# A change to a kernel

A Trainium2 kernel in Tile for eight cores. Each change is traced through the code before it is run; then its result is given, and at the end why.

## The inputs

From the reference program:

~~~python
kernel_name = 'mk_flamingo_gated_d1_seqx_r4_e72141'
~~~

The reference program's inputs, by name, type and shape, before any split over the cores:

~~~text
x: bfloat16 [8, 512, 256]
ctx_512: bfloat16 [8, 1601, 128]
g_xattn: bfloat16 [1]
g_ffn: bfloat16 [1]
L0_xattn_Wk: bfloat16 [256, 256]
L0_xattn_bk: bfloat16 [256]
L0_xattn_Wq: bfloat16 [256, 256]
L0_xattn_bq: bfloat16 [256]
L0_xattn_Wv: bfloat16 [256, 256]
L0_xattn_bv: bfloat16 [256]
L0_xattn_Wck: bfloat16 [128, 256]
L0_xattn_bck: bfloat16 [256]
L0_xattn_Wcq: bfloat16 [256, 256]
L0_xattn_bcq: bfloat16 [256]
L0_xattn_Wcv: bfloat16 [128, 256]
L0_xattn_bcv: bfloat16 [256]
L0_xattn_Wp: bfloat16 [256, 256]
L0_xattn_bp: bfloat16 [256]
L0_ffn_router_W: bfloat16 [2, 256, 6]
L0_ffn_router_b: bfloat16 [2, 6]
L0_ffn_gate_bias: bfloat16 [2, 6]
L0_ffn_exp_Wup: bfloat16 [6, 256, 256]
L0_ffn_exp_bup: bfloat16 [6, 256]
L0_ffn_exp_Wg: bfloat16 [6, 256, 256]
L0_ffn_exp_bg: bfloat16 [6, 256]
L0_ffn_exp_Wdown: bfloat16 [6, 256, 256]
L0_ffn_exp_bdown: bfloat16 [6, 256]
L0_ffn_share_Wup: bfloat16 [256, 512]
L0_ffn_share_bup: bfloat16 [512]
L0_ffn_share_Wg: bfloat16 [256, 256]
L0_ffn_share_bg: bfloat16 [256]
L0_ffn_share_Wdown: bfloat16 [256, 256]
L0_ffn_share_bdown: bfloat16 [256]
L0_ffn_norm_w: bfloat16 [2, 256]
~~~

## The kernel

This version passes the check below. Parts that the changes do not touch are left out, as marked.

~~~python
import concourse.bass as bass
from concourse import mybir
BF = mybir.dt.bfloat16
F32 = mybir.dt.float32
I32 = mybir.dt.int32
H16 = mybir.dt.float16
F32R = mybir.dt.float32r
AF = mybir.ActivationFunctionType
OP = mybir.AluOpType
AX = mybir.AxisListType
PSUM = bass.MemoryType.PSUM
T = 512
NK = 1601
NKT = 13
SAFE2 = (60.0 / 0.25) ** 2
H = 16
E = 6
def input_shard_spec():
    b = ("core_a", "core_b", "hbm")
    return {"x": (b, None, None), "ctx_512": (b, None, None)}
def kernel(tc, ins, outs):
    nc = tc.nc
    out = outs[0]
    ctxs = []
    def pool(**kw):
        c = tc.tile_pool(**kw)
        p = c.__enter__()
        ctxs.append(c)
        return p
    cst = pool(name="cst", bufs=1)
    wrk = pool(name="wrk", bufs=2)
    pp = pool(name="pp", bufs=5)
    ps_a = pool(name="ps_a", bufs=2, space=PSUM)
    ps_m = pool(name="ps_m", bufs=2, space=PSUM)
    ps_s_ctx = tc.tile_pool(name="ps_s", bufs=2, space=PSUM)
    ps_s = ps_s_ctx.__enter__()
    def mm_tile(shape, dt=F32):
        return ps_m.tile(shape, dt, name="mm", tag="mm")
    ident = cst.tile([128, 128], BF, name="ident")
# ... lines 40 to 42 left out
    rows1 = cst.tile([8, 128], BF, name="rows1")
    ctx_sb = cst.tile([128, NKT, 128], BF, name="ctx_sb")
    nc.vector.memset(ctx_sb[:, 12, :], 0.0)
    identh = cst.tile([128, 128], H16, name="identh")
# ... lines 47 to 49 left out
    ones_r = cst.tile([1, 128], H16, name="ones_r")
    nc.vector.memset(ones_r[:], 1.0)
    zfull = cst.tile([128, 512], BF, name="zfull")
    nc.gpsimd.memset(zfull[:], 0.0)
    zrow = cst.tile([1, 512], BF, name="zrow")
    nc.vector.memset(zrow[:], 0.0)
    blk = cst.tile([128, 8], F32, name="blk")
    nc.vector.tensor_reduce(blk[:], ident[:].rearrange("p (a b) -> p a b", b=16), op=OP.add, axis=AX.X)
    blkw = cst.tile([128, 216], BF, name="blkw")
    nc.gpsimd.memset(blkw[:], 0.0)
    ones32 = cst.tile([32, 128], BF, name="ones32")
    nc.vector.memset(ones32[:], 1.0)
    x_sb = cst.tile([128, 4, 256], BF, name="x_sb")
# ... lines 63 to 65 left out
    def load_w(name, rows=256, cols=256, eng=None):
        t = cst.tile([128, rows // 128, cols], BF, name="w_" + name)
        (eng or nc.sync).dma_start(out=t[:], in_=ins[name][:, :].rearrange("(c p) n -> p c n", p=128))
        return t
# ... lines 70 to 84 left out
    rows2 = cst.tile([34, 128], BF, name="rows2")
# ... lines 86 to 92 left out
    bprow = cst.tile([1, 256], BF, name="bprow")
    ld(out=bprow[:], in_=ins["L0_xattn_bp"][:].unsqueeze(0))
    bdn = cst.tile([8, 256], BF, name="bdn")
# ... lines 96 to 98 left out
    gts = cst.tile([128, 2], BF, name="gts")
    ld(out=gts[:, 0:1], in_=ins["g_xattn"][:].partition_broadcast(128))
    ld(out=gts[:, 1:2], in_=ins["g_ffn"][:].partition_broadcast(128))
    rbb = cst.tile([128, 2, 2, 6], BF, name="rbb")
    ld(out=rbb[:, :, 0, :], in_=ins["L0_ffn_router_b"][:, :].partition_broadcast(128))
    ld(out=rbb[:, :, 1, :], in_=ins["L0_ffn_gate_bias"][:, :].partition_broadcast(128))
    nwb = cst.tile([128, 2, 256], BF, name="nwb")
    ld(out=nwb[:], in_=ins["L0_ffn_norm_w"][:, :].partition_broadcast(128))
    rw = cst.tile([128, 2, 2, 6], BF, name="rw")
    ld(out=rw[:], in_=ins["L0_ffn_router_W"][:, :, :].rearrange("j (c p) e -> p j c e", p=128))
    pt = mm_tile([128, 16], BF)
    nc.tensor.transpose(pt[:, 0:8], rows1[:], ident[0:8, 0:8])
    bqk = cst.tile([128, 8], F32, name="bqk")
    nc.vector.tensor_copy(bqk[:], pt[:, 0:8])
    mhalf = cst.tile([128, 2], F32, name="mhalf")
    nc.gpsimd.memset(mhalf[:], -0.5)
    def rsqrt(dst, src, n, tag):
# ... lines 116 to 118 left out
        hb = wrk.tile([128, n], F32, name="rs_h", tag="rs_h" + tag)
        nc.vector.tensor_scalar(hb[:], src, -0.5, None, op0=OP.mult)
        i = wrk.tile([128, n], I32, name="rs_i", tag="rs_i" + tag)
# ... lines 122 to 124 left out
        for it in range(2):
            t = wrk.tile([128, n], F32, name="rs_t", tag="rs_t" + tag)
            nc.vector.tensor_tensor(t[:], y, y, op=OP.mult)
            nc.vector.tensor_tensor(t[:], t[:], hb[:], op=OP.mult)
            o = dst if it == 1 else wrk.tile([128, n], F32, name="rs_y", tag="rs_y" + tag)[:]
            nc.vector.scalar_tensor_tensor(o, t[:], 1.5, y, op0=OP.add, op1=OP.mult)
            y = o
    def layernorm(dsts, srcs, tag, zero=None):
        n = len(srcs)
        mv = wrk.tile([128, n, 2], F32, name="ln_mv", tag="ln_mv" + tag)
        for i in range(n):
            st = wrk.tile([128, 6], F32, name="ln_st", tag="ln_st")
            nc.vector.bn_stats(st[:], srcs[i])
            nc.vector.bn_aggr(mv[:, i, :], st[:])
        ve = wrk.tile([128, n], F32, name="ln_ve", tag="ln_ve" + tag)
# ... lines 140 to 143 left out
        r = wrk.tile([128, n], F32, name="ln_r", tag="ln_r" + tag)
# ... lines 145 to 147 left out
    xn = cst.tile([128, 4, 256], H16, name="xn")
    xnT = cst.tile([128, 2, T], H16, name="xnT")
    def ln_half(ch, eng):
        ts = range(2 * ch, 2 * ch + 2)
        layernorm([xn[:, t, :] for t in ts], [x_sb[:, t, :] for t in ts], "a")
        ptx = mm_tile([128, 2, 256], H16)
        for c in range(2):
            for u, t in enumerate(ts):
                nc.tensor.transpose(ptx[:, c, 128 * u:128 * u + 128], xn[:, t, 128 * c:128 * c + 128], identh[:])
        eng(xnT[:, :, 256 * ch:256 * ch + 256], ptx[:])
    ctxT = cst.tile([128, NKT * 128], BF, name="ctxT")
    def ctx_t(q, eng):
        n = 4 if q < 3 else 1
        ptx = mm_tile([128, 512], BF)
        for t in range(n):
            nc.tensor.transpose(ptx[:, 128 * t:128 * t + 128], ctx_sb[:, 4 * q + t, :], ident[:])
        eng(ctxT[:, 512 * q:512 * q + 128 * n], ptx[:, 0:128 * n])
    ctx_t(0, nc.scalar.copy)
    ln_half(0, nc.vector.tensor_copy)
    identf = cst.tile([128, 128], F32, name="identf")
    nc.gpsimd.tensor_copy(identf[:], identh[:])
    nc.gpsimd.tensor_copy(blkw[:, 104:112], blk[:])
    def vec_bias(dst, src, col):
        nc.vector.tensor_scalar(dst, src, bqk[:, col:col + 1], None, op0=OP.add)
    def act_bias(dst, src, col):
        nc.scalar.activation(dst, src, AF.Identity, bias=bqk[:, col:col + 1])
    qz = {k: [cst.tile([128, 2, 8, 256], H16, name=f"qz{k}{G}", tag=f"qz{k}{G}") for G in range(2)] for k in "sc"}
    kT = {"s": [cst.tile([128, T], H16, name=f"kT{G}") for G in range(2)],
          "c": [cst.tile([128, NKT * 128], H16, name=f"ckT{G}") for G in range(2)]}
    for G in range(2):
        nc.gpsimd.memset(kT["c"][G][:, NK:], 0.0)
    vS = cst.tile([128, 4, H, 17], H16, name="vS")
    vC = cst.tile([128, NKT, H, 17], H16, name="vC")
    nc.gpsimd.memset(vS[:, :, :, 16], 1.0)
    nc.gpsimd.memset(vC[:, :, :, 16], 1.0)
    qraw = {k: [cst.tile([128, T], H16, name=f"q{k}{G}") for G in range(2)] for k in "sc"}
    def proj_x(w, G, ch, bi, dst, evac=None):
        p = mm_tile([128, 256])
        for c in range(2):
            nc.tensor.matmul(p[:], w[:, c, 128 * G:128 * G + 128], xnT[:, c, 256 * ch:256 * ch + 256],
                             start=(c == 0), stop=(c == 1))
        (evac or vec_bias)(dst[:, 256 * ch:256 * ch + 256], p[:], bi + G)
    def proj_q(kind, G, ch, evac=None):
        w, bi = (wq, 0) if kind == "s" else (wcq, 2)
        proj_x(w, G, ch, bi, qraw[kind][G], evac)
    def mask_q(kind, G, ch, heads):
        for h in heads:
            nc.vector.tensor_scalar(qz[kind][G][:, ch, h, :], qraw[kind][G][:, 256 * ch:256 * ch + 256],
                                    blk[:, h:h + 1], None, op0=OP.mult)
    def proj_k(G, ch, evac=None):
        proj_x(wk, G, ch, 4, kT["s"][G], evac)
    def proj_ck(G, q, evac=None):
        n = 512 if q < 3 else NK - 1536
        p = mm_tile([128, 512])
        nc.tensor.matmul(p[:, 0:n], wck[:, 0, 128 * G:128 * G + 128], ctxT[:, 512 * q:512 * q + n], start=True, stop=True)
        (evac or vec_bias)(kT["c"][G][:, 512 * q:512 * q + n], p[:, 0:n], 6 + G)
    def proj_vs(ch):
        t = 2 * ch
        p = mm_tile([128, 2, 256])
        for u in range(2):
            for c in range(2):
                nc.tensor.matmul(p[:, u, :], xnT[:, c, 128 * (t + u):128 * (t + u) + 128], wv[:, c, :],
                                 start=(c == 0), stop=(c == 1))
        nc.vector.tensor_copy(vS[:, t:t + 2, :, 0:16], p[:].rearrange("p t (h d) -> p t h d", d=16))
    def proj_vc(t):
        m = min(2, NKT - t)
        p = mm_tile([128, 2, 256])
        for u in range(m):
            nc.tensor.matmul(p[:, u, :], ctxT[:, 128 * (t + u):128 * (t + u) + 128], wcv[:, 0, :], start=True, stop=True)
        nc.vector.tensor_copy(vC[:, t:t + m, :, 0:16], p[:, 0:m, :].rearrange("p t (h d) -> p t h d", d=16))
# ... lines 218 to 232 left out
    def need_pv(kind, kt):
        if kind == "c" and kt % 2 == 0:
            proj_vc(kt)
        elif kind == "s" and kt == 0:
            proj_vs(0)
    flag_i = cst.tile([1, 1], I32, name="flag_i")
    flag_v = []
    def phase_a_fill():
# ... lines 241 to 270 left out
        yield
        pieces = [qraw["s"][0][:], qraw["s"][1][:], qraw["c"][0][:], qraw["c"][1][:], kT["s"][0][:], kT["s"][1][:]]
        for q in range(4):
            n = 512 if q < 3 else NK - 1536
            for G in range(2):
                pieces.append(kT["c"][G][:, 512 * q:512 * q + n])
        npc = len(pieces)
        pn = mm_tile([8 * npc, 512])
        sqs = {}
        masks = [(k, G, hs) for k in "cs" for G in range(2) for hs in (range(4), range(4, 8))]
        for i in range(npc + 2):
            if i < npc:
                sq = wrk.tile([128, 512], BF, name="sq", tag="sq", bufs=3)
                n = pieces[i].shape[-1]
                nc.vector.tensor_tensor(sq[:, 0:n], pieces[i], pieces[i], op=OP.mult)
                sqs[i] = (sq, n)
            if i < len(masks):
                mask_q(masks[i][0], masks[i][1], 1, masks[i][2])
            if i >= 2:
                sq, n = sqs.pop(i - 2)
                o = 8 * (i - 2)
                nc.tensor.matmul(pn[:, 0:n], blkw[:, 104 - o:104 - o + 8 * npc], sq[:, 0:n], start=(i == 2),
                                 stop=(i == npc + 1), skip_group_check=True)
            yield
        nm = wrk.tile([8 * npc, 1], F32, name="nm", tag="nm", bufs=1)
        nc.vector.tensor_reduce(nm[:], pn[:], op=OP.max, axis=AX.X)
        yield
        yield
        p = mm_tile([1, 8 * npc])
        nc.tensor.matmul(p[:], nm[:], identf[0:8 * npc, 0:8 * npc], start=True, stop=True)
        yield
        row = wrk.tile([1, 14, 8], F32, name="nrow", tag="nrow", bufs=1)
        nc.vector.tensor_copy(row[:, 0:npc, :].rearrange("p a b -> p (a b)"), p[:])
        for i in (8, 10, 12):
            nc.vector.tensor_tensor(row[:, 6:8, :], row[:, 6:8, :], row[:, i:i + 2, :], op=OP.max)
        nc.vector.tensor_tensor(row[:, 0:4, :], row[:, 0:4, :], row[:, 4:8, :], op=OP.mult)
        f1 = wrk.tile([1, 2], BF, name="f1", tag="f1", bufs=1)
        f2 = wrk.tile([1, 1], F32, name="f2", tag="f2", bufs=1)
        nc.vector.tensor_reduce(f2[:], row[:, 0:4, :], op=OP.max, axis=AX.XY)
        nc.vector.tensor_scalar(f2[:], f2[:], SAFE2, None, op0=OP.is_le)
        nc.vector.tensor_scalar(f1[:, 0:1], f2[:], -1.0, 1.0, op0=OP.mult, op1=OP.add)
        nc.vector.tensor_copy(flag_i[:], f1[:, 0:1])
        yield
        yield
        yield
        ET = mybir.EngineType
        with tc.manual_schedule(engines={ET.PE, ET.DVE, ET.Activation}):
            flag_v.append(nc.values_load(flag_i[0:1, 0:1], min_val=0, max_val=1))
            nc.vector.tensor_copy(rwf[:], rw[:])
            nc.scalar.activation(bfh[:], bff[:], AF.Copy, scale=0.5)
        yield
    bff = cst.tile([128, 34], F32, name="bff")
    bfh = cst.tile([128, 34], F32, name="bfh")
    brow = cst.tile([1, 256], H16, name="brow")
    tg = cst.tile([128, 2], F32, name="tg")
    rwf = cst.tile([128, 2, 2, 6], F32R, name="rwf")
    def ffn_prep():
        pt = mm_tile([128, 64], BF)
        nc.tensor.transpose(pt[:, 0:34], rows2[:], ident[0:34, 0:34])
        nc.vector.tensor_copy(bff[:], pt[:, 0:34])
        nc.scalar.activation(tg[:], gts[:], AF.Tanh)
        yield
        bvs = cst.tile([128, 2], H16, name="bvs")
        nc.vector.tensor_tensor(bvs[:], bff[:, 30:32], bff[:, 32:34], op=OP.add)
        pb = mm_tile([1, 256])
        for c in range(2):
            nc.tensor.matmul(pb[:], bvs[:, c:c + 1], wp[:, c, :], start=(c == 0), stop=(c == 1))
        nc.vector.tensor_tensor(brow[:], pb[:], bprow[:], op=OP.add)
        yield
    def tile_r(name, cols=256):
        return cst.tile([128, 2, cols], F32R, name="w_" + name)
    def load_r(t, name, e=None):
        src = ins[name][:, :] if e is None else ins[name][e, :, :]
        nc.gpsimd.tensor_copy(t[0:1, 0, 0:1], kT["c"][0][0:1, 0:1])
        nc.gpsimd.dma_start(out=t[:], in_=src.rearrange("(c p) n -> p c n", p=128))
    swup = tile_r("swup", 512)
    swg = tile_r("swg")
    swd = tile_r("swd")
    swdh = tile_r("swdh")
    ew = {}
    for n in ("Wup", "Wg", "Wdown"):
        ew[n] = [cst.tile([128, 2, 256], F32R, name=f"e{n}{e}") for e in range(E)]
    sel = cst.tile([8, 8, 128], H16, name="sel")
    def weight_loads():
        load_r(swup, "L0_ffn_share_Wup")
        yield
        load_r(swg, "L0_ffn_share_Wg")
        yield
        load_r(swd, "L0_ffn_share_Wdown")
        yield
        for e in range(E):
            for n in ("Wup", "Wg", "Wdown"):
                load_r(ew[n][e], "L0_ffn_exp_" + n, e)
                yield
            if e == 0:
                nc.gpsimd.tensor_scalar(swdh[:], swd[:].bitcast(F32), 0.5, None, op0=OP.mult)
                nc.gpsimd.memset(sel[:], 0.0)
                nc.gpsimd.affine_select(out=sel[:], in_=sel[:], compare_op=OP.not_equal, fill=1.0, base=0,
                                        pattern=[[-1, 8], [0, 128]], channel_multiplier=1)
                yield
    every = cst.tile([128, 8, 512], BF, name="every")
    def attention(chs, ys, mT=None, first=False, last_acc=None, deferred=None):
        W, nt = 256, 2
        items = []
        for ch in chs:
# ... lines 376 to 381 left out
            for g in range(4):
                for bi, b in enumerate(blocks):
                    items.append((ch, g, bi == 0, bi == len(blocks) - 1, *b))
        n0 = 15
        scs, accs = {}, {}
        def scores(i):
            ch, g, b0, b1, kind, kt, qs, w = items[i]
            q0 = 256 * ch
            G, hb = g // 2, 4 * (g % 2)
            sc = ps_s.tile([128, 4, 256], F32, name="sc", tag="sc")
            kk = kT[kind][G][:, 128 * kt:128 * kt + 128]
            qq = qz[kind][G][:, ch, :, qs - q0:qs - q0 + w]
            if mT is None:
                for j in range(0, 4, 2):
                    nc.tensor.matmul(sc[:, j:j + 2, 0:w], kk, qq[:, hb + j:hb + j + 2, :], start=True, stop=True)
            else:
                for j in range(4):
                    r = 16 * (kind == "c") + 4 * g + j
                    mrow = wrk.tile([32, 256], BF, name="mrow", tag="mrow")
                    nc.vector.tensor_scalar(mrow[:, 0:w], mT[:, qs:qs + w], identf[0:32, r:r + 1], None, op0=OP.mult)
                    nc.tensor.matmul(sc[:, j, 0:w], kk, qq[:, hb + j, :], start=True, stop=False)
                    nc.tensor.matmul(sc[:, j, 0:w], ones32[:], mrow[:, 0:w], start=False, stop=True)
            scs[i] = sc
        def exps(i):
            ch, g, b0, b1, kind, kt, qs, w = items[i]
            q0 = 256 * ch
            sc = scs.pop(i)
            p = pp.tile([128, 4, 256], BF, name="p", tag="p")
            nc.scalar.activation(p[:, :, 0:w], sc[:, :, 0:w], AF.Exp, scale=0.25)
            if kind == "s" and kt * 128 >= q0:
                nc.gpsimd.affine_select(out=p[:, :, 0:128], in_=p[:, :, 0:128],
                                        pattern=[[0, 4], [1, 128]], base=0, channel_multiplier=-1,
                                        compare_op=OP.is_ge, fill=0.0)
            return p
        def pv(i, p):
            ch, g, b0, b1, kind, kt, qs, w = items[i]
            q0 = 256 * ch
            if b0 and last_acc is not None and g == 3:
                accs[ch, g] = last_acc
            elif b0:
                at = ps_a.tile([128, 512], F32, name="acc", tag="acc")
# ... lines 423 to 425 left out
            if b0:
                nc.tensor.matmul(at[:, 0:ncol], zrow[:, 0:128], zrow[:, 0:ncol],
                                 start=True, stop=False, skip_group_check=True)
            acc = at[:, 0:ncol].rearrange("p (a b c d) -> p a b c d", a=nt, b=2, c=4)
            rows = 65 if (kind == "c" and kt == 12) else 128
            v = vS if kind == "s" else vC
            for j in range(4):
                for u in range(w // 128):
                    qt = (qs - q0) // 128 + u
                    nc.tensor.matmul(acc[:, qt, 0 if kind == "s" else 1, j, :],
                                     p[0:rows, j, 128 * u:128 * u + 128],
                                     v[0:rows, kt, 4 * g + j, :],
                                     start=False, stop=False, skip_group_check=True)
            y = ys[ch]
            def finish():
                rc = wrk.tile([128, nt * 8], F32, name="rc", tag="rc")
                af = acc.rearrange("p a b c d -> p (a b c) d")
                with tc.high_priority():
                    nc.vector.reciprocal(rc[:], af[:, :, 16])
                ym = wrk.tile([128, nt, 2, 64], F32, name="ym", tag="ym")
                with tc.high_priority():
                    nc.vector.tensor_tensor(ym[:].rearrange("p a b (c d) -> p (a b c) d", d=16), af[:, :, 0:16],
                                            rc[:].unsqueeze(2).to_broadcast([128, nt * 8, 16]), op=OP.mult)
                nc.gpsimd.tensor_tensor(y[:, :, 64 * g:64 * g + 64], ym[:, :, 0, :], ym[:, :, 1, :], op=OP.add)
            if b1:
# ... lines 451 to 455 left out
        def prep(fn, i):
            if first and 0 <= i < n0:
                fn(items[i][4], items[i][5])
# ... lines 459 to 464 left out
        for i in range(len(items)):
# ... lines 466 to 473 left out
            yield
        pv(len(items) - 1, last)
    def row_max():
        mT = cst.tile([32, T], BF, name="mT")
        for qt in range(4):
            m = wrk.tile([128, 32], F32, name="mx", tag="mx", bufs=1)
            for h in range(16):
                G = h // 8
                lq = {k: qz[k][G][:, qt // 2, h % 8, 128 * (qt % 2):128 * (qt % 2) + 128] for k in "sc"}
                n = 128 * qt + 128
                sc = ps_s.tile([128, 4, 256], F32, name="sc", tag="sc")
                s1 = sc[:].rearrange("p a b -> p (a b)")
                nc.tensor.matmul(s1[:, 0:n], lq["s"], kT["s"][G][:, 0:n], start=True, stop=True)
                st = wrk.tile([128, 512], F32, name="mst", tag="yz", bufs=1)
                nc.vector.tensor_copy(st[:, 0:n], s1[:, 0:n])
                nc.gpsimd.affine_select(out=st[:, n - 128:n], in_=st[:, n - 128:n], pattern=[[-1, 128]], base=0,
                                        channel_multiplier=1, compare_op=OP.is_ge, fill=-3.0e38)
                nc.vector.tensor_reduce(m[:, h:h + 1], st[:, 0:n], op=OP.max, axis=AX.X)
                mc = wrk.tile([128, 4], F32, name="mxc", tag="mxc")
                for q in range(4):
                    nq = 512 if q < 3 else NK - 1536
                    if q % 2 == 0:
                        sc = ps_s.tile([128, 4, 256], F32, name="sc", tag="sc")
                        s1 = sc[:].rearrange("p a b -> p (a b)")
                    o = 512 * (q % 2)
                    nc.tensor.matmul(s1[:, o:o + nq], lq["c"], kT["c"][G][:, 512 * q:512 * q + nq], start=True, stop=True)
                    nc.vector.tensor_reduce(mc[:, q:q + 1], s1[:, o:o + nq], op=OP.max, axis=AX.X)
                nc.vector.tensor_reduce(m[:, 16 + h:17 + h], mc[:], op=OP.max, axis=AX.X)
            mb = wrk.tile([128, 32], BF, name="mxb", tag="mxb", bufs=1)
            nc.vector.tensor_scalar(mb[:], m[:], -1.0, None, op0=OP.mult)
            pm = mm_tile([32, 128], BF)
            nc.tensor.transpose(pm[:], mb[:], ident[:])
            nc.vector.tensor_copy(mT[:, 128 * qt:128 * qt + 128], pm[:])
        return mT
    def attn_post(q0, y, res, tail, zero=None):
        W, nt = 256, 2
        yT = wrk.tile([128, 2, W], H16, name="yT", tag="yT")
        pty = mm_tile([128, 2, W], H16)
        for u in range(nt):
            for c in range(2):
# ... lines 514 to 517 left out
        x1 = wrk.tile([128, nt, 256], F32, name="x1", tag="x1")
        for u in range(nt):
            po = mm_tile([128, 256])
            for c in range(2):
                nc.tensor.matmul(po[:], yT[:, c, 128 * u:128 * u + 128], wp[:, c, :], start=(c == 0), stop=False)
            nc.tensor.matmul(po[:], ones_r[:], brow[:], start=False, stop=True)
            nc.vector.scalar_tensor_tensor(x1[:, u, :], po[:], tg[:, 0:1], x_sb[:, q0 // 128 + u, :],
                                           op0=OP.mult, op1=OP.add)
        yield
        xf = wrk.tile([128, nt, 256], F32, name="xf", tag="xf")
        layernorm([xf[:, u, :] for u in range(nt)], [x1[:, u, :] for u in range(nt)], "b" if tail else "m", zero)
        res.append((x1, xf))
        for _ in range(4):
            yield
    def to_T(xf, W):
        nt = W // 128
        xfT = wrk.tile([128, 2, W], F32R, name="xfT", tag="xfT", bufs=1)
        xfR = wrk.tile([128, 2, W], F32R, name="xfR", tag="xfR", bufs=1)
        ptx = mm_tile([128, 2, W])
        for u in range(nt):
            for c in range(2):
                nc.tensor.transpose(ptx[:, c, 128 * u:128 * u + 128], xf[:, u, 128 * c:128 * c + 128], identf[:])
        nc.vector.tensor_copy(xfR[:], ptx[:])
        nc.vector.tensor_tensor(xfT[:], ptx[:], xfR[:].bitcast(F32), op=OP.subtract)
        return xfT, xfR
    def ffn(x1, xf, q0, W, ob, tail, gate_tile=None):
        nt = W // 128
        for j in range(2):
            hbs, hws, pgts, avs = {}, {}, {}, {}
            wT = wrk.tile([8, W], H16, name="wT", tag="wT")
            wB = wrk.tile([128, E, W], H16, name="wB", tag="wB", bufs=1)
            wb = wrk.tile([128, nt, 8], H16, name="wb", tag="wb")
            z = ps_a.tile([128, nt, 256], F32, name="z", tag="acc")
            nc.tensor.matmul(z[:].rearrange("p a b -> p (a b)"), zrow[:, 0:128], zrow[:, 0:nt * 256],
                             start=True, stop=False, skip_group_check=True)
            if tail:
                for _ in range(8 if j == 0 else 6):
                    nc.tensor.matmul(z[:].rearrange("p a b -> p (a b)"), zfull[:, 0:128], zfull[:], start=False, stop=False,
                                     skip_group_check=True)
            xfT, xfR = to_T(xf, W)
            yield
            yield
            yield
            def router():
                pg = mm_tile([128, nt, 8])
                for u in range(nt):
                    for i in range(4):
                        xs, c = (xfR, xfT)[i // 2], i % 2
                        nc.tensor.matmul(pg[:, u, 0:6], xs[:, c, 128 * u:128 * u + 128], rwf[:, j, c, :],
                                         start=(i == 0), stop=(i == 3))
                gb = wrk.tile([128, nt, 2, 8], F32, name="gb", tag="gb")
                nc.vector.memset(gb[:, :, :, 6:8], -1e30)
                nc.vector.tensor_tensor(gb[:, :, 0, 0:6], pg[:, :, 0:6],
                                        rbb[:, j, 0, :].unsqueeze(1).to_broadcast([128, nt, 6]), op=OP.add)
                nc.vector.tensor_tensor(gb[:, :, 1, 0:6], gb[:, :, 0, 0:6],
                                        rbb[:, j, 1, :].unsqueeze(1).to_broadcast([128, nt, 6]), op=OP.add)
                m8 = wrk.tile([128, nt, 8], F32, name="m8", tag="m8")
                selw = wrk.tile([128, nt, 6], F32, name="selw", tag="selw")
                gm = wrk.tile([128, nt, 6], F32, name="gm", tag="gm")
                sm = wrk.tile([128, nt], F32, name="sm", tag="sm")
                for u in range(nt):
                    nc.vector.max(m8[:, u, :], gb[:, u, 1, :])
                for u in range(nt):
                    nc.vector.tensor_scalar(selw[:, u, :], gb[:, u, 1, 0:6], m8[:, u, 1:2], 0.5, op0=OP.is_ge, op1=OP.mult)
                nc.vector.tensor_tensor(gm[:], selw[:], gb[:, :, 0, 0:6], op=OP.mult)
                nc.vector.tensor_reduce(sm[:], gm[:], op=OP.add, axis=AX.X)
                nc.vector.tensor_tensor(gm[:], gb[:, :, 0, 0:6], sm[:].unsqueeze(2).to_broadcast([128, nt, 6]), op=OP.subtract)
                nc.scalar.activation(gm[:], gm[:], AF.Tanh)
                nc.vector.scalar_tensor_tensor(wb[:, :, 0:6], gm[:], 1.0, selw[:], op0=OP.add, op1=OP.mult)
                nc.vector.memset(wb[:, :, 6:8], 1.0)
            def router_t():
                ptw = mm_tile([8, W], H16)
                for u in range(nt):
                    nc.tensor.transpose(ptw[:, 128 * u:128 * u + 128], wb[:, u, :], identh[:])
                nc.vector.tensor_copy(wT[:], ptw[:])
            def spread(e):
                pw = mm_tile([128, 2, W])
                for u in range(2):
                    nc.tensor.matmul(pw[:, u, :], sel[:, e + u, :], wT[:], start=True, stop=True)
                if tail:
                    nc.scalar.copy(wB[:, e:e + 2, :], pw[:])
                else:
                    nc.vector.tensor_scalar(wB[:, e:e + 2, :], pw[:], 0.5, None, op0=OP.mult)
            def bias_down():
                for u in range(nt):
                    nc.tensor.matmul(z[:, u, :], wT[:, 128 * u:128 * u + 128], bdn[:], start=False, stop=False,
                                     skip_group_check=True)
            def wsel(e):
                if e < E:
                    return (lambda hc, ic: ew["Wup"][e][:, hc, 128 * ic:128 * ic + 128],
                            lambda ic, jc: ew["Wg"][e][:, ic, 128 * jc:128 * jc + 128],
                            lambda ic: ew["Wdown"][e][:, ic, :], 2 * e, 12 + 2 * e)
                q = e - E
                return (lambda hc, ic: swup[:, hc, 256 * q + 128 * ic:256 * q + 128 * ic + 128],
                        lambda ic, jc: swg[:, ic, 128 * jc:128 * jc + 128],
                        lambda ic: (swd if tail else swdh)[:, ic, :], 24 + 2 * q, 28)
            def up_(e):
                up, gw, dn, bu, bg = wsel(e)
                ph = mm_tile([128, 2, W])[:]
                for ic in range(2):
                    for hc in range(2):
                        nc.tensor.matmul(ph[:, ic, :], up(hc, ic), xfR[:, hc, :], start=(hc == 0), stop=(hc == 1))
                hb = wrk.tile([128, 2, W], F32R, name="hb", tag="hb", bufs=4)
                for ic in range(2):
                    if tail and (e >= E or ic == 1):
                        nc.scalar.activation(hb[:, ic, :], ph[:, ic, :], AF.Identity, bias=bff[:, bu + ic:bu + ic + 1])
                    else:
                        nc.vector.tensor_scalar(hb[:, ic, :], ph[:, ic, :], bff[:, bu + ic:bu + ic + 1], None, op0=OP.add)
                hbs[e] = hb
            def hw_(e):
                hb = hbs[e]
                hw = (pp.tile([128, 2, W], F32, name="hw", tag="p") if tail else
                      wrk.tile([128, 2, W], F32, name="gh", tag="gh", bufs=2))
                nc.gpsimd.tensor_tensor(hw[:], hb[:].bitcast(F32), wB[:, e, :].unsqueeze(1).to_broadcast([128, 2, W]),
                                        op=OP.mult)
                hws[e] = hw
            def gate_(e):
                up, gw, dn, bu, bg = wsel(e)
                hb = hbs.pop(e)
                pgt = gate_tile() if tail else mm_tile([128, 2, W])[:]
                for jc in range(2):
                    for ic in range(2):
                        nc.tensor.matmul(pgt[:, jc, :], gw(ic, jc), hb[:, ic, :], start=(ic == 0), stop=(ic == 1))
                sg = (pp.tile([128, 2, W], F32, name="sgt", tag="p") if tail else
                      wrk.tile([128, 2, W], F32, name="sg", tag="sg", bufs=2))
                av = wrk.tile([128, 2, W], F32R, name="av", tag="av", bufs=3)
                if tail:
                    for jc in range(2):
                        nc.scalar.activation(sg[:, jc, :], pgt[:, jc, :], AF.Silu, bias=bff[:, bg + jc:bg + jc + 1])
                    nc.vector.tensor_tensor(av[:], sg[:], hws.pop(e)[:] if e < E else hb[:].bitcast(F32), op=OP.mult)
                else:
                    hw = hws.pop(e) if e < E else wrk.tile([128, 2, W], F32, name="gh", tag="gh", bufs=2)
                    hsrc = hw[:] if e < E else hb[:].bitcast(F32)
                    for jc in range(2):
                        nc.scalar.activation(sg[:, jc, :], pgt[:, jc, :], AF.Tanh, bias=bfh[:, bg + jc:bg + jc + 1], scale=0.5)
                        nc.vector.scalar_tensor_tensor(hw[:, jc, :], pgt[:, jc, :], bff[:, bg + jc:bg + jc + 1],
                                                       hsrc[:, jc, :], op0=OP.add, op1=OP.mult)
                    nc.vector.scalar_tensor_tensor(av[:], sg[:], 1.0, hw[:], op0=OP.add, op1=OP.mult)
                avs[e] = av
            def down_(e):
                up, gw, dn, bu, bg = wsel(e)
                av = avs.pop(e)
                for u in range(nt):
                    for ic in range(2):
                        nc.tensor.matmul(z[:, u, :], av[:, ic, 128 * u:128 * u + 128], dn(ic), start=False,
                                         stop=False, skip_group_check=True)
            plan = ("U6 U7 R G6 G7 U0 D6 W D7 P0 H0 P2 U1 H1 P4 G0 U2 H2 G1 U3 H3 D0 G2 U4 H4 D1 G3 U5 H5 D2 G4 D3 G5 D4 B D5" if tail else
                    "U6 R - G6 U7 - - G7 - W P0 D6 U0 H0 P2 - U1 H1 D7 G0 P4 U2 H2 G1 - U3 H3 D0 G2 - U4 H4 D1 G3 - U5 H5 D2 G4 - D3 G5 - B D4 - - - D5")
            zb = z[:].rearrange("p a b -> p (a b)")
            def warm_():
                nc.tensor.matmul(zb, zfull[:, 0:128], zfull[:], start=False, stop=False, skip_group_check=True)
            for op in plan.split():
                n = int(op[1:]) if len(op) > 1 else 0
                {"U": lambda: up_(n), "G": lambda: gate_(n), "D": lambda: down_(n), "R": router, "W": router_t,
                 "P": lambda: spread(n), "B": bias_down, "X": warm_, "H": lambda: hw_(n), "-": lambda: None}[op[0]]()
                if op[0] != "H":
                    yield
            yz = wrk.tile([128, nt, 256], F32, name="yz", tag="yz", bufs=1)
            mv = wrk.tile([128, nt, 2], F32, name="rm_mv", tag="rm_mv")
            for u in range(nt):
                nc.vector.tensor_tensor(yz[:, u, :], z[:, u, :], xf[:, u, :], op=OP.add)
                st = wrk.tile([128, 6], F32, name="rm_st", tag="rm_st")
                nc.vector.bn_stats(st[:], yz[:, u, :])
                nc.vector.bn_aggr(mv[:, u, :], st[:])
            ms = wrk.tile([128, nt], F32, name="ms", tag="ms")
            nc.vector.tensor_tensor(ms[:], mv[:, :, 0], mv[:, :, 0], op=OP.mult)
            nc.vector.scalar_tensor_tensor(ms[:], ms[:], 1e-6, mv[:, :, 1], op0=OP.add, op1=OP.add)
            r = wrk.tile([128, nt], F32, name="rm_r", tag="rm_r")
            rsqrt(r[:], ms[:], nt, "c" if tail else "m")
            xf = wrk.tile([128, nt, 256], F32, name="xf2", tag=f"xf2{j}", bufs=1)
            for u in range(nt):
                nc.vector.scalar_tensor_tensor(xf[:, u, :], yz[:, u, :], r[:, u:u + 1], nwb[:, j, :],
                                               op0=OP.mult, op1=OP.mult)
            for _ in range(7):
                yield
        for u in range(nt):
            nc.vector.scalar_tensor_tensor(ob[:, 256 * u:256 * u + 256], xf[:, u, :], tg[:, 1:2], x1[:, u, :],
                                           op0=OP.mult, op1=OP.add)
    def gather(ob, q0, W):
        nt = W // 128
        ev = (cst.tile([128, 8, 512], BF, name="every0", tag="qzc0") if q0 == 0 else every)[:]
        with tc.collective(replica_groups=[list(range(8))], shared_outs=[ev], sems=1) as cc:
            (recv,) = cc.sems
            cc.remote_dma_broadcast_einops(ev, ob[:], remote_sem=recv, repeat="R p f -> S p R f")
            cc.wait_inc(recv, 16, acquire=[ev])
        for b in range(8):
            nc.sync.dma_start(out=out[b, q0:q0 + W, :].rearrange("(u p) c -> p u c", p=128),
                              in_=ev[:, b, :].rearrange("p (u c) -> p u c", c=256))
    def weave(main, *fills):
        fills = [[g, ratio, -ratio * start] for g, ratio, start in fills]
        for _ in main:
            for f in fills:
                if f[0] is None:
                    continue
                f[2] += f[1]
                while f[2] >= 1.0 and f[0] is not None:
                    f[2] -= 1.0
                    try:
                        next(f[0])
                    except StopIteration:
                        f[0] = None
        for f in fills:
            if f[0] is not None:
                for _ in f[0]:
                    pass
    def chain(*gs):
        for g in gs:
            yield from g
    r = []
    obs = [cst.tile([128, 512], BF, name=f"ob{i}") for i in range(2)]
    y0 = cst.tile([128, 2, 256], H16, name="y0")
    y1 = cst.tile([128, 2, 256], H16, name="y1")
    def post_ffn():
        yield
        yield from attn_post(0, y0, r, False)
        yield from ffn(r[0][0], r[0][1], 0, 256, obs[0], False)
    PE, POOL = mybir.EngineType.PE, mybir.EngineType.Pool
    fin = []
    ys = [y0, y1]
    with tc.manual_schedule(engines={PE}):
        weave(attention([0, 1], ys, first=True, deferred=fin), (ffn_prep(), 0.2, 30), (phase_a_fill(), 0.8, 6),
              (weight_loads(), 0.6, 3), (post_ffn(), 1.8, 61))
    with tc.If(flag_v[0] > 0, preferred_fallthrough_block=True):
        mT = row_max()
        for _ in attention([0], ys, mT):
            pass
        rs = []
        for _ in attn_post(0, y0, rs, True):
            pass
        for _ in ffn(rs[0][0], rs[0][1], 0, 256, obs[0], True,
                     lambda: ps_s.tile([128, 4, 256], F32, name="sc", tag="sc")[:, 0:2, :]):
            pass
        for _ in attention([1], ys, mT, last_acc=fin[1]):
            pass
    warm = wrk.tile([128, 1], F32, name="warm", tag="warm", bufs=1)
    nc.scalar.activation(warm[:], obs[0][:, 0:1], AF.Silu, scale=0.0)
    ps_s_ctx.__exit__(None, None, None)
    ps_t = pool(name="ps_t", bufs=4, space=PSUM, reuse_waits="tile")
    with tc.manual_schedule(engines={PE, POOL}):
        fin[0]()
        for _ in attn_post(256, y1, r, True, warm[:, 0:1]):
            pass
        for i, _ in enumerate(ffn(r[1][0], r[1][1], 256, 256, obs[1], True,
                                 lambda: ps_t.tile([128, 2, 256], F32, name="gt", tag="gt")[:])):
            if i == 46:
                gather(obs[0], 0, 256)
    gather(obs[1], 256, 256)
    for c in reversed(ctxs):
        c.__exit__(None, None, None)
~~~

## The check

Each version is built for the chip and then run in the instruction-level simulator with its race detector on. The run must end, and the outputs must be finite and agree with the reference within bounds. A version can fail by a data race, a semaphore race, a deadlock, NaN or inf, wrong values, a read of memory that it has not written, or a refusal by the build. The simulator fills memory that was never written with NaN and refuses most reads of bytes that still belong to an earlier tile. Tile gives a tile its slot at its first write; tiles of one tag take their slots in the order in which the code first writes them, while other ready work may be reordered; a deadlock over slots is found when the kernel is built.

## Change 1, to the kernel above

~~~diff
--- before.py
+++ after.py
@@ -317,17 +317,21 @@
         with tc.manual_schedule(engines={ET.PE, ET.DVE, ET.Activation}):
             flag_v.append(nc.values_load(flag_i[0:1, 0:1], min_val=0, max_val=1))
             nc.vector.tensor_copy(rwf[:], rw[:])
-            nc.scalar.activation(bfh[:], bff[:], AF.Copy, scale=0.5)
+            nc.scalar.activation(tgc[:], tg[:], AF.Copy)
         yield
     bff = cst.tile([128, 34], F32, name="bff")
-    bfh = cst.tile([128, 34], F32, name="bfh")
+    bfb = cst.tile([128, 34], BF, name="bfb")
+    bgc = cst.tile([128, 16], F32, name="bgc")
+    bgh = cst.tile([128, 16], F32, name="bgh")
     brow = cst.tile([1, 256], H16, name="brow")
     tg = cst.tile([128, 2], F32, name="tg")
+    tgc = cst.tile([128, 2], F32, name="tgc")
     rwf = cst.tile([128, 2, 2, 6], F32R, name="rwf")
     def ffn_prep():
         pt = mm_tile([128, 64], BF)
         nc.tensor.transpose(pt[:, 0:34], rows2[:], ident[0:34, 0:34])
         nc.vector.tensor_copy(bff[:], pt[:, 0:34])
+        nc.vector.tensor_copy(bfb[:], pt[:, 0:34])
         nc.scalar.activation(tg[:], gts[:], AF.Tanh)
         yield
         bvs = cst.tile([128, 2], H16, name="bvs")
@@ -344,22 +348,20 @@
         nc.gpsimd.tensor_copy(t[0:1, 0, 0:1], kT["c"][0][0:1, 0:1])
         nc.gpsimd.dma_start(out=t[:], in_=src.rearrange("(c p) n -> p c n", p=128))
     swup = tile_r("swup", 512)
-    swg = tile_r("swg")
+    wfu = [tile_r(f"wfu{e}") for e in range(E + 2)]
     swd = tile_r("swd")
     swdh = tile_r("swdh")
     ew = {}
-    for n in ("Wup", "Wg", "Wdown"):
+    for n in ("Wup", "Wdown"):
         ew[n] = [cst.tile([128, 2, 256], F32R, name=f"e{n}{e}") for e in range(E)]
     sel = cst.tile([8, 8, 128], H16, name="sel")
     def weight_loads():
         load_r(swup, "L0_ffn_share_Wup")
         yield
-        load_r(swg, "L0_ffn_share_Wg")
-        yield
         load_r(swd, "L0_ffn_share_Wdown")
         yield
         for e in range(E):
-            for n in ("Wup", "Wg", "Wdown"):
+            for n in ("Wup", "Wdown"):
                 load_r(ew[n][e], "L0_ffn_exp_" + n, e)
                 yield
             if e == 0:
@@ -368,6 +370,46 @@
                 nc.gpsimd.affine_select(out=sel[:], in_=sel[:], compare_op=OP.not_equal, fill=1.0, base=0,
                                         pattern=[[-1, 8], [0, 128]], channel_multiplier=1)
                 yield
+    def fuse_weights():
+        def load_b(tag, src):
+            t = wrk.tile([128, 2, 256], BF, name=tag, tag=tag, bufs=1 if tag == "wsg" else 2)
+            nc.gpsimd.tensor_copy(t[0:1, 0, 0:1], kT["c"][0][0:1, 0:1])
+            nc.sync.dma_start(out=t[:], in_=src.rearrange("(c p) n -> p c n", p=128))
+            return t
+        sg_b = load_b("wsg", ins["L0_ffn_share_Wg"][:, :])
+        order = [E, E + 1] + list(range(E))
+        def pair(e):
+            if e < E:
+                return (load_b("wub", ins["L0_ffn_exp_Wup"][e, :, :]), load_b("wgb", ins["L0_ffn_exp_Wg"][e, :, :]))
+            return (load_b("wub", ins["L0_ffn_share_Wup"][:, 256 * (e - E):256 * (e - E) + 256]), sg_b)
+        nxt = pair(order[0])
+        for k, e in enumerate(order):
+            wub, wgb = nxt
+            bu, bg = (2 * e, 12 + 2 * e) if e < E else (24 + 2 * (e - E), 28)
+            if k + 1 < len(order):
+                nxt = pair(order[k + 1])
+            ptw = mm_tile([128, 2, 256], BF)
+            for ic in range(2):
+                for hc in range(2):
+                    nc.tensor.transpose(ptw[:, ic, 128 * hc:128 * hc + 128], wub[:, hc, 128 * ic:128 * ic + 128], ident[:])
+            wuT = wrk.tile([128, 2, 256], BF, name="wuT", tag="wuT", bufs=1)
+            nc.vector.tensor_copy(wuT[:], ptw[:])
+            yield
+            pb = mm_tile([128, 2])
+            for jc in range(2):
+                for ic in range(2):
+                    nc.tensor.matmul(pb[:, jc:jc + 1], wgb[:, ic, 128 * jc:128 * jc + 128], bfb[:, bu + ic:bu + ic + 1],
+                                     start=(ic == 0), stop=(ic == 1))
+            nc.vector.tensor_tensor(bgc[:, 2 * e:2 * e + 2], pb[:], bff[:, bg:bg + 2], op=OP.add)
+            nc.vector.tensor_scalar(bgh[:, 2 * e:2 * e + 2], bgc[:, 2 * e:2 * e + 2], 0.5, None, op0=OP.mult)
+            yield
+            pw = mm_tile([128, 2, 256])
+            for hc in range(2):
+                for ic in range(2):
+                    nc.tensor.matmul(pw[:, hc, :], wuT[:, ic, 128 * hc:128 * hc + 128], wgb[:, ic, :],
+                                     start=(ic == 0), stop=(ic == 1))
+            nc.vector.tensor_copy(wfu[e][:], pw[:])
+            yield
     every = cst.tile([128, 8, 512], BF, name="every")
     def attention(chs, ys, mT=None, first=False, last_acc=None, deferred=None):
         W, nt = 256, 2
@@ -543,7 +585,7 @@
     def ffn(x1, xf, q0, W, ob, tail, gate_tile=None):
         nt = W // 128
         for j in range(2):
-            hbs, hws, pgts, avs = {}, {}, {}, {}
+            hws, sgs, avs = {}, {}, {}
             wT = wrk.tile([8, W], H16, name="wT", tag="wT")
             wB = wrk.tile([128, E, W], H16, name="wB", tag="wB", bufs=1)
             wb = wrk.tile([128, nt, 8], H16, name="wb", tag="wb")
@@ -605,72 +647,71 @@
             def wsel(e):
                 if e < E:
                     return (lambda hc, ic: ew["Wup"][e][:, hc, 128 * ic:128 * ic + 128],
-                            lambda ic, jc: ew["Wg"][e][:, ic, 128 * jc:128 * jc + 128],
-                            lambda ic: ew["Wdown"][e][:, ic, :], 2 * e, 12 + 2 * e)
+                            lambda ic: ew["Wdown"][e][:, ic, :], 2 * e)
                 q = e - E
                 return (lambda hc, ic: swup[:, hc, 256 * q + 128 * ic:256 * q + 128 * ic + 128],
-                        lambda ic, jc: swg[:, ic, 128 * jc:128 * jc + 128],
-                        lambda ic: (swd if tail else swdh)[:, ic, :], 24 + 2 * q, 28)
+                        lambda ic: (swd if tail else swdh)[:, ic, :], 24 + 2 * q)
             def up_(e):
-                up, gw, dn, bu, bg = wsel(e)
+                up, dn, bu = wsel(e)
                 ph = mm_tile([128, 2, W])[:]
                 for ic in range(2):
                     for hc in range(2):
                         nc.tensor.matmul(ph[:, ic, :], up(hc, ic), xfR[:, hc, :], start=(hc == 0), stop=(hc == 1))
-                hb = wrk.tile([128, 2, W], F32R, name="hb", tag="hb", bufs=4)
+                hw = wrk.tile([128, 2, W], F32, name="gh", tag="gh", bufs=3)
                 for ic in range(2):
-                    if tail and (e >= E or ic == 1):
-                        nc.scalar.activation(hb[:, ic, :], ph[:, ic, :], AF.Identity, bias=bff[:, bu + ic:bu + ic + 1])
+                    b = bff[:, bu + ic:bu + ic + 1]
+                    if e < E:
+                        nc.vector.scalar_tensor_tensor(hw[:, ic, :], ph[:, ic, :], b, wB[:, e, :], op0=OP.add, op1=OP.mult)
+                    elif tail:
+                        nc.scalar.activation(hw[:, ic, :], ph[:, ic, :], AF.Identity, bias=b)
                     else:
-                        nc.vector.tensor_scalar(hb[:, ic, :], ph[:, ic, :], bff[:, bu + ic:bu + ic + 1], None, op0=OP.add)
-                hbs[e] = hb
-            def hw_(e):
-                hb = hbs[e]
-                hw = (pp.tile([128, 2, W], F32, name="hw", tag="p") if tail else
-                      wrk.tile([128, 2, W], F32, name="gh", tag="gh", bufs=2))
-                nc.gpsimd.tensor_tensor(hw[:], hb[:].bitcast(F32), wB[:, e, :].unsqueeze(1).to_broadcast([128, 2, W]),
-                                        op=OP.mult)
+                        nc.vector.tensor_scalar(hw[:, ic, :], ph[:, ic, :], b, None, op0=OP.add)
                 hws[e] = hw
             def gate_(e):
-                up, gw, dn, bu, bg = wsel(e)
-                hb = hbs.pop(e)
                 pgt = gate_tile() if tail else mm_tile([128, 2, W])[:]
                 for jc in range(2):
-                    for ic in range(2):
-                        nc.tensor.matmul(pgt[:, jc, :], gw(ic, jc), hb[:, ic, :], start=(ic == 0), stop=(ic == 1))
+                    for hc in range(2):
+                        nc.tensor.matmul(pgt[:, jc, :], wfu[e][:, hc, 128 * jc:128 * jc + 128], xfR[:, hc, :],
+                                         start=(hc == 0), stop=(hc == 1))
                 sg = (pp.tile([128, 2, W], F32, name="sgt", tag="p") if tail else
                       wrk.tile([128, 2, W], F32, name="sg", tag="sg", bufs=2))
+                for jc in range(2):
+                    c = 2 * e + jc
+                    if tail:
+                        nc.scalar.activation(sg[:, jc, :], pgt[:, jc, :], AF.Silu, bias=bgc[:, c:c + 1])
+                    else:
+                        nc.scalar.activation(sg[:, jc, :], pgt[:, jc, :], AF.Tanh, bias=bgh[:, c:c + 1], scale=0.5)
+                sgs[e] = (sg, pgt)
+            def act_(e):
+                sg, pgt = sgs.pop(e)
+                hw = hws.pop(e)
                 av = wrk.tile([128, 2, W], F32R, name="av", tag="av", bufs=3)
                 if tail:
+                    (nc.gpsimd if e in (7, 1, 3) else nc.vector).tensor_tensor(av[:], sg[:], hw[:], op=OP.mult)
+                else:
                     for jc in range(2):
-                        nc.scalar.activation(sg[:, jc, :], pgt[:, jc, :], AF.Silu, bias=bff[:, bg + jc:bg + jc + 1])
-                    nc.vector.tensor_tensor(av[:], sg[:], hws.pop(e)[:] if e < E else hb[:].bitcast(F32), op=OP.mult)
-                else:
-                    hw = hws.pop(e) if e < E else wrk.tile([128, 2, W], F32, name="gh", tag="gh", bufs=2)
-                    hsrc = hw[:] if e < E else hb[:].bitcast(F32)
-                    for jc in range(2):
-                        nc.scalar.activation(sg[:, jc, :], pgt[:, jc, :], AF.Tanh, bias=bfh[:, bg + jc:bg + jc + 1], scale=0.5)
-                        nc.vector.scalar_tensor_tensor(hw[:, jc, :], pgt[:, jc, :], bff[:, bg + jc:bg + jc + 1],
-                                                       hsrc[:, jc, :], op0=OP.add, op1=OP.mult)
+                        c = 2 * e + jc
+                        nc.vector.scalar_tensor_tensor(hw[:, jc, :], pgt[:, jc, :], bgc[:, c:c + 1], hw[:, jc, :],
+                                                       op0=OP.add, op1=OP.mult)
                     nc.vector.scalar_tensor_tensor(av[:], sg[:], 1.0, hw[:], op0=OP.add, op1=OP.mult)
                 avs[e] = av
             def down_(e):
-                up, gw, dn, bu, bg = wsel(e)
+                up, dn, bu = wsel(e)
                 av = avs.pop(e)
                 for u in range(nt):
                     for ic in range(2):
                         nc.tensor.matmul(z[:, u, :], av[:, ic, 128 * u:128 * u + 128], dn(ic), start=False,
                                          stop=False, skip_group_check=True)
-            plan = ("U6 U7 R G6 G7 U0 D6 W D7 P0 H0 P2 U1 H1 P4 G0 U2 H2 G1 U3 H3 D0 G2 U4 H4 D1 G3 U5 H5 D2 G4 D3 G5 D4 B D5" if tail else
-                    "U6 R - G6 U7 - - G7 - W P0 D6 U0 H0 P2 - U1 H1 D7 G0 P4 U2 H2 G1 - U3 H3 D0 G2 - U4 H4 D1 G3 - U5 H5 D2 G4 - D3 G5 - B D4 - - - D5")
+            plan = ("U6 G6 A6 R U7 G7 A7 G0 W D6 P0 U0 A0 G1 P2 U1 A1 D7 P4 G2 U2 A2 D0 G3 U3 A3 D1 G4 U4 A4 D2 G5 U5 A5 D3 B D4 D5" if tail else
+                    "U6 R G6 A6 U7 - W G7 A7 - P0 D6 - P2 U0 G0 A0 D7 P4 U1 G1 A1 - U2 G2 A2 D0 - U3 G3 A3 D1 - U4 G4 A4 D2 - U5 G5 A5 D3 - B - D4 - - D5")
             zb = z[:].rearrange("p a b -> p (a b)")
             def warm_():
                 nc.tensor.matmul(zb, zfull[:, 0:128], zfull[:], start=False, stop=False, skip_group_check=True)
             for op in plan.split():
                 n = int(op[1:]) if len(op) > 1 else 0
                 {"U": lambda: up_(n), "G": lambda: gate_(n), "D": lambda: down_(n), "R": router, "W": router_t,
-                 "P": lambda: spread(n), "B": bias_down, "X": warm_, "H": lambda: hw_(n), "-": lambda: None}[op[0]]()
-                if op[0] != "H":
+                 "P": lambda: spread(n), "B": bias_down, "X": warm_, "A": lambda: act_(n), "-": lambda: None}[op[0]]()
+                if op[0] != "A":
                     yield
             yz = wrk.tile([128, nt, 256], F32, name="yz", tag="yz", bufs=1)
             mv = wrk.tile([128, nt, 2], F32, name="rm_mv", tag="rm_mv")
@@ -691,7 +732,7 @@
             for _ in range(7):
                 yield
         for u in range(nt):
-            nc.vector.scalar_tensor_tensor(ob[:, 256 * u:256 * u + 256], xf[:, u, :], tg[:, 1:2], x1[:, u, :],
+            nc.vector.scalar_tensor_tensor(ob[:, 256 * u:256 * u + 256], xf[:, u, :], tgc[:, 1:2], x1[:, u, :],
                                            op0=OP.mult, op1=OP.add)
     def gather(ob, q0, W):
         nt = W // 128
@@ -736,7 +777,7 @@
     ys = [y0, y1]
     with tc.manual_schedule(engines={PE}):
         weave(attention([0, 1], ys, first=True, deferred=fin), (ffn_prep(), 0.2, 30), (phase_a_fill(), 0.8, 6),
-              (weight_loads(), 0.6, 3), (post_ffn(), 1.8, 61))
+              (weight_loads(), 0.6, 3), (fuse_weights(), 0.5, 22), (post_ffn(), 1.8, 61))
     with tc.If(flag_v[0] > 0, preferred_fallthrough_block=True):
         mT = row_max()
         for _ in attention([0], ys, mT):
@@ -759,7 +800,7 @@
             pass
         for i, _ in enumerate(ffn(r[1][0], r[1][1], 256, 256, obs[1], True,
                                  lambda: ps_t.tile([128, 2, 256], F32, name="gt", tag="gt")[:])):
-            if i == 46:
+            if i == 40:
                 gather(obs[0], 0, 256)
     gather(obs[1], 256, 256)
     for c in reversed(ctxs):
~~~

### Trace

1. The hunks, in diff order.
 - `phase_a_fill`: the `bfh` copy becomes `tgc` from `tg`.
 - Constants: `bfh` goes; `bfb`, `bgc`, `bgh`, `tgc` come. `ffn_prep` gains a `bfb` copy.
 - Weights: `swg` and `ew["Wg"]` go; eight `wfu` tiles of 2048 B come. `weight_loads` drops the Wg loads.
 - New generator `fuse_weights`: tags wsg, wub, wgb, wuT, and mm banks.
 - `ffn`: `up_`, `gate_`, new `act_`, `wsel`, both plans; tag hb goes and gh gets 3 buffers.
 - Output step: `tgc` replaces `tg`.
 - `weave`: `(fuse_weights(), 0.5, 22)` added. The gather index moves from 46 to 40.

2. Is `tgc` sound? `tg` is written by `nc.scalar.activation(tg[:], gts[:], AF.Tanh)`, in the same first segment of `ffn_prep` that writes `bff`, the source of the old copy in this place. The replacement therefore needs `ffn_prep`'s first segment just as before. `phase_a_fill` is partly left out, so its exact trip cannot be counted. The source moves nowhere later than the old source, since both come from one segment.

3. Is the fused algebra right? `ptw[:, ic, 128*hc:...]` receives the transpose of `wub[:, hc, 128*ic:...]`, so `wuT` has intermediate rows on partitions and hidden columns along the free dimension. Then `pw[:, hc, :]` sums over ic of wuT.T times `wgb[:, ic, :]`, which is Wup times Wg. The bias `pb` is Wg.T times bu, and `bff[:, bg:bg+2]` is added. Indices: expert 0 has bu=0, bg=12; expert 5 has bu=10, bg=22; shared half 7 has bu=26, bg=28. The gate rows match the old `wsel`. The columns `2*e` of `bgc` reach 15 of 16. The formula holds.

4. Are the operands legal? The transposes take bf16 into a bf16 PSUM tile, and the products are bf16 into fp32 PSUM. `pw` fills 2*256*4 = 2048 B, one bank. `tensor_tensor(bgc, pb, bff)` has one PSUM input. In `up_`, `scalar_tensor_tensor` reads `ph` from PSUM and `wB` from SBUF. In `act_`, the GpSimd form reads `sg`, `hw` and writes `av`, all SBUF, so the Trainium skill's PSUM page, which denies GpSimd any PSUM access, is respected.

5. When does each generator run? `weave` starts a fill at `-ratio * start` and adds `ratio` per main trip; `next` is called once the sum reaches 1.
 - `fuse_weights`: starts at -11.0. Trip 24 gives 1.0, so the first segment (loads, transposes, `wuT`) runs on trip 24. Trip 26 runs the second segment, trip 28 the third.
 - `ffn_prep`: starts at -6.0. Trip 35 gives 1.0 (trip 36 if rounding falls short). Nothing of it is executed before that.

6. Who writes the second segment's operands? On trip 26, k=0, e=6, bu=24, bg=28. The code issues `nc.tensor.matmul(pb[:, jc:jc + 1], wgb[...], bfb[:, bu + ic:bu + ic + 1], ...)` on `bfb[:, 24:26]`, then adds `bff[:, 28:30]`. The only printed write of `bfb` is `nc.vector.tensor_copy(bfb[:], pt[:, 0:34])` in `ffn_prep`, nine trips later. The name is new in this diff, so no left-out line of the earlier kernel can write it. `bff` too has its printed writer only in `ffn_prep`.

7. Could something bring the write forward? The list order in `weave` puts `ffn_prep` first, but that only decides order inside one trip. Dependencies follow traced accesses: at the time of the matmul there is no earlier write of `bfb` for it to wait on, and the later copy becomes a write after a read. PE is moreover under `manual_schedule`, so its matmul stays at its traced place; the transpose feeding `pt` comes behind it on PE. Could main end before trip 26, so that the drain loop runs `ffn_prep` first? `attention([0, 1], ...)` has two chunks, four groups each, and at least the context tiles up to `kt == 12`; the loop yields once per item, so well over 26 trips occur. The read before the write is certain. It also recurs: e=7 on trip 32 reads `bfb[:, 26:28]`. The tile has no slot at its first read either, since a slot is given at the first write.

8. Remaining places, briefly: slots of the new tags. wub and wgb have two slots; pair k+1 is loaded before the uses of pair k, and pair k-1 has finished its uses in program order. wsg serves only e=6 and 7 from one tile. Each mm tile is evacuated within its segment, save the gate tile, which `G` and the adjacent `A` bracket. These close.

9. The av tag with three buffers, tail plan: A6, A7, D6, A0, A1 leave 7, 0, 1 live; D7 then A2 leaves 0, 1, 2; the same pattern runs to A5 with 3, 4, 5, then D3, D4, D5. Never four. gh has at most one live tile. `wB` for expert 2 comes from P2 before U2, and for expert 4 from P4 before U4.

10. Are the `wfu` tiles written before use? Segment 24, the last, runs on trip 70. `post_ffn` first runs near trip 62; its G5 lies dozens of yields later at 1.8 per trip, after trip 70, while wfu6 was traced on trip 28. No fault here.

11. Is there space? Removed: swg 2048, Wg 12288, hb 8192, bfh 160, sum 22688. Added: wfu 16384, gh 2048, wsg 1024, wub 2048, wgb 2048, wuT 1024, small tiles 256, sum 24832. The growth is 2144 B. A sum of the printed tiles at 32 B padding gives about 144096 for cst, 56896 for wrk (rsqrt's tags partly assumed) and 10240 for pp: 211232 before and 213376 after, against 212992 for 208 KiB. The skill calls that limit approximate, and part of the sum rests on left-out lines, so a refusal for space is possible but not established.

12. Weighing. The certain fault is the read of `bfb` (and `bff`) on trip 26 ahead of the writer on trip 35; it holds on every schedule. NaN would be its consequence if it were let through, and the space limit is a lesser alternative. The forecast is a failure by reading memory that was never written.

Verdict before the run: it reads memory that it has not written, or goes out of bounds (chance of passing: 4 in 100).

### Result

The version read memory that it had not written, or went out of bounds.

~~~text
concourse.bass_interp.WorkerFailure: Worker process crashed during simulation: 1 (exit code 1), 2 (exit code 1), 3 (exit code 1), 4 (exit code 1), 5 (exit code 1), 6 (exit code 1), 7 (exit code 1), 8 (exit code 1)
Worker 1 raised RuntimeError: Attempt to read data for sbuf tensor bfb_242 (id: 58) accessed memory that's uninitialized
(The other workers' errors are in this exception's `raised`, and on stderr.)
~~~

## Trying a fix

Step 6 names the fault: worker 1's uninitialized `bfb_242` is the `bfb` read on trip 26, before `ffn_prep` writes it on trip 35 or 36. A repair must trace the second fusing segment after that write; delaying `fuse_weights` also cures `bff` and `bfb[:, 26:28]`.

~~~diff
--- before.py
+++ after.py
@@ -778,5 +778,5 @@
     with tc.manual_schedule(engines={PE}):
         weave(attention([0, 1], ys, first=True, deferred=fin), (ffn_prep(), 0.2, 30), (phase_a_fill(), 0.8, 6),
-              (weight_loads(), 0.6, 3), (fuse_weights(), 0.5, 22), (post_ffn(), 1.8, 61))
+              (weight_loads(), 0.6, 3), (fuse_weights(), 0.5, 33), (post_ffn(), 1.8, 61))
     with tc.If(flag_v[0] > 0, preferred_fallthrough_block=True):
         mT = row_max()
~~~

The first fused bias now falls on trip 37, after `ffn_prep` on trip 35 or 36. The last product, `wfu[5]`, moves from trip 70 to 81; counting only printed yields, its first reader G5 comes no earlier than trip 85, and the other pairs have similar or wider margins. Space is unchanged. A hidden fault in the rewritten gates or in PSUM slot order is the remaining risk, and a pass is likely. Chance of passing: 85 in 100.

The patched version passed the check.

The run confirms that a later start for `fuse_weights` suffices; the patched version was not run on a chip. The patch cures the fault: the write of `bfb` now precedes each read of it. It gives up the earlier placing of the fusing, and by the printed yields only four trips remain between `wfu[5]` and G5. Moving `ffn_prep` forward is another place to mend.

## Why change 1 failed

Tile takes dependencies from traced accesses, so a read traced before the first write of its bytes has nothing to wait for, and the write is ordered behind it. The trace order comes from the ratios and starts in `weave`. Before the change no fusing fill existed, and `post_ffn`, which holds readers of `bff`, starts only on trip 62.

A chip would be harmed (not run): by the code, `bgc` and `bgh` for experts 6 and 7 would be formed from old bytes of `bfb` and `bff`.

The trace in hindsight. The forecast was right. Steps 5 and 6 decided it; trips 24, 26 and 35 recount correctly, as does trip 70 in step 10. Step 8 is false in "Each mm tile is evacuated within its segment, save the gate tile": `pn` in `phase_a_fill` is also an mm tile, written by 14 matmuls over separate segments and reduced only afterwards, and the `p` tile after it is copied to `row` one segment after its matmul. Step 7's "no slot" at the first read did not stop the build: the build finished and the simulator read `bfb_242` as an SBUF tensor. Step 11 rested on left-out lines and assumed tags; the version reached simulation and the patched version passed with the same tiles, so a refusal for space is ruled out. Step 7's trip count rested on the partly left-out `blocks`, step 2 on the left-out part of `phase_a_fill`.

To carry over. When a change adds a generator to a `weave` that reads a tile written by another generator, work out from ratio and start the trip of the first read and of the write. Tile orders accesses as traced and cannot move a later write in front.
